# A change to a kernel

A Trainium2 kernel in raw Bass for eight cores. Each change is traced through the code before it is run; then its result is given, and at the end why.

## The inputs

From the reference program:

~~~python
kernel_name = 'mk_prb_d1_jaxref_2048_5848e3'
def setup_inputs(seed: int = 0):
    np.random.seed(seed)
    _w = jnp.asarray
    def _L0_attn_setup():
        import jax, jax.numpy as jnp
        import numpy as np
        HIDDEN = 2048
        NUM_HEADS = 16
        HEAD_DIM = HIDDEN // NUM_HEADS
        SCALE = HEAD_DIM ** (-0.5)
        key = jax.random.key(seed)
        ks = jax.random.split(key, 5)
        B, S = (2, 2048)
        init = HIDDEN ** (-0.5)
        return {'hidden_states': jax.random.normal(ks[0], (B, S, HIDDEN), dtype=jnp.float32), 'Wq': jax.random.normal(ks[1], (HIDDEN, HIDDEN), dtype=jnp.float32) * init, 'Wk': jax.random.normal(ks[2], (HIDDEN, HIDDEN), dtype=jnp.float32) * init, 'Wv': jax.random.normal(ks[3], (HIDDEN, HIDDEN), dtype=jnp.float32) * init, 'Wo': jax.random.normal(ks[4], (HIDDEN, HIDDEN), dtype=jnp.float32) * init}
    _L0_attn_in = _L0_attn_setup()
    def _L0_ffn_setup():
        import jax, jax.numpy as jnp
        import numpy as np
        B_, S, D = (4, 4096, 2048)
        OUT = 2048
        E, R = (8, 16)
        ALPHA = 32.0
        SCALING = ALPHA / R
        key = jax.random.key(seed)
        ks = jax.random.split(key, 6)
        x = jax.random.normal(ks[0], (B_, S, D), dtype=jnp.float32)
        W_base = jax.random.normal(ks[1], (OUT, D), dtype=jnp.float32) * D ** (-0.5)
        b_base = jax.random.normal(ks[2], (OUT,), dtype=jnp.float32) * 0.01
        router_W = jax.random.normal(ks[3], (E, D), dtype=jnp.float32) * D ** (-0.5)
        A = jax.random.normal(ks[4], (E, R, D), dtype=jnp.float32) * D ** (-0.5)
        Bw = jax.random.normal(ks[5], (E, OUT, R), dtype=jnp.float32) * 0.02
        return {'x': x, 'W_base': W_base, 'b_base': b_base, 'router_W': router_W, 'A': A, 'Bw': Bw}
    _L0_ffn_in = _L0_ffn_setup()
    _d = {
        "L0_attn_hidden_states": _L0_attn_in["hidden_states"],
        "L0_attn_Wq": _L0_attn_in["Wq"],
        "L0_attn_Wk": _L0_attn_in["Wk"],
        "L0_attn_Wv": _L0_attn_in["Wv"],
        "L0_attn_Wo": _L0_attn_in["Wo"],
        "L0_ffn_W_base": _L0_ffn_in["W_base"],
        "L0_ffn_b_base": _L0_ffn_in["b_base"],
        "L0_ffn_router_W": _L0_ffn_in["router_W"],
        "L0_ffn_A": _L0_ffn_in["A"],
        "L0_ffn_Bw": _L0_ffn_in["Bw"],
    }
    _x0 = _d["L0_attn_hidden_states"]
    _d["L0_attn_hidden_states"] = jax.random.normal(jax.random.fold_in(jax.random.key(seed), 1), (4, 2048, 2048), dtype=_x0.dtype)
    del _x0
    return _d
~~~

## The kernel

This version passes the check below. Parts that the changes do not touch are left out, as marked.

~~~python
import numpy as np
import ml_dtypes
import concourse.bass as bass
import concourse.mybir as mybir
from contextlib import ExitStack
from concourse.bass_utils import run_bass_kernel_spmd
F32 = mybir.dt.float32
BF16 = mybir.dt.bfloat16
AF = mybir.ActivationFunctionType
ALU = mybir.AluOpType
AX = mybir.AxisListType
D = 2048
S = 2048
SO = 1024
H = 16
E = 8
R = 16
NC_ = 16
TW = 256
NX = S // TW
XT = NC_ * TW
NT = S // 128
ER = E * R
AW = ER + E
WC = NC_ * 128
SCALE = 128.0 ** -0.5
SHIFT = -24.0
EPS = 1e-5
LAG = 3
NP = 5
BY_ROW = (5, 6, 7)
PRO = (("V", 0), ("V", 1), ("V", 2), ("V", 3), ("K", 0), ("Q", 0), ("V", 4), ("V", 5), ("V", 6), ("V", 7), ("K", 1),
       ("Q", 1), ("V", 8), ("V", 9), ("V", 10), ("V", 11), ("K", 2), ("V", 12), ("V", 13), ("V", 14), ("K", 3),
       ("V", 15))
def pro_evicted(m):
    n = sum(kind == "V" for kind, _ in PRO[:m + 1])
    return n, m + 1 - n
def slot_units(h):
    if h < 15:
        units = [("K", s, 16) for s in range(4)] + [("Q", s, 16) for s in range(2)]
        if h < 12:
            units += [("V", 4 * (h % 4) + i, 16) for i in range(4)]
        return units
    return [("A", t, 4) for t in range(8)] + [("B", 0, 16), ("T", 0, 2), ("B", 1, 16)]
def ticks_after(h, t):
    total = sum(u[2] for u in slot_units(h))
    steps = 15 if 12 <= h < 15 else 16
    return min(total, -(-total * (t + 1) // steps))
def units_ending(h, t):
    out, at = [], 0
    before = ticks_after(h, t - 1) if t > 0 else 0
    for i, u in enumerate(slot_units(h)):
        at += u[2]
        if before < at <= ticks_after(h, t):
            out.append(i)
    return out
UNITS_BEFORE = [sum(10 if k < 12 else 6 for k in range(h)) for h in range(16)]
def turn(h, t):
    return 16 * h + t + max(h - 1, 0) + (1 if h >= 1 and t >= 2 else 0)
def sum_turn(h):
    return 16 * (h + 1) + 2 + h if h < 15 else turn(15, 15) + 1
def build():
    nc = bass.Bass("TRN2", target_bir_lowering=False)
    x_d = nc.dram_tensor("x", [NX, 128, NC_, TW], F32, kind="ExternalInput").ap()
    wq_d = nc.dram_tensor("wq", [H, 128, WC], F32, kind="ExternalInput").ap()
    wk_d = nc.dram_tensor("wk", [H, 128, WC], F32, kind="ExternalInput").ap()
    wv_d = nc.dram_tensor("wv", [4, 4, 128, WC], F32, kind="ExternalInput").ap()
    wo_d = nc.dram_tensor("wo", [NC_, 128, WC], F32, kind="ExternalInput").ap()
    wb_d = nc.dram_tensor("wb", [NC_, 128, WC], F32, kind="ExternalInput").ap()
    aw_d = nc.dram_tensor("aw", [128, NC_ * AW], F32, kind="ExternalInput").ap()
    bw_d = nc.dram_tensor("bw", [ER, D], F32, kind="ExternalInput").ap()
    bb_d = nc.dram_tensor("bb", [128, NC_], F32, kind="ExternalInput").ap()
    eye_d = nc.dram_tensor("eye", [128, 128], BF16, kind="ExternalInput").ap()
    xt_d = nc.dram_tensor("xt", [len(BY_ROW), 128, 2, D], F32, kind="ExternalInput").ap()
    y_d = nc.dram_tensor("y", [D, SO], F32, kind="ExternalOutput").ap()
    with ExitStack() as top:
        EC = top.enter_context
        def sb(name, shape, dt):
            return EC(nc.sbuf_tensor(name, shape, dt))
        xn_s = sb("xn_s", [128, NX * XT], BF16)
        attn_s = sb("attn_s", [128, H * SO], BF16)
# ... lines 82 to 93 left out
        mean_s = sb("mean_s", [128, 128], BF16)
# ... lines 95 to 108 left out
        sq_s = attn_s[:, 0:2 * XT]
# ... lines 110 to 113 left out
        mb_s = scr[:, 6 * TW:8 * TW]
        rb_s = scr[:, 8 * TW:16 * TW]
        xt_s = (attn_s[:, 12 * 1024:16 * 1024], attn_s[:, XT:2 * XT])
        stg_s = v_s[:, 0:NT * 512].bitcast(F32)
        P0 = EC(nc.psum_tensor("P0", [128, 1024], F32))
        P1 = EC(nc.psum_tensor("P1", [128, 1024], F32))
        PAV = EC(nc.psum_tensor("PAV", [128, 1024], F32))
        PPJ = EC(nc.psum_tensor("PPJ", [128, 1024], F32))
        PS = (P0, P1)
        def bank(b):
            return (P0, P1, PAV, PPJ)[b // 2][:, (b % 2) * 512:(b % 2 + 1) * 512]
        def sem(name):
            return EC(nc.semaphore(name))
        d_x = [sem(f"d_x{i}") for i in range(2 * NX)]
        d_xt = [sem(f"d_xt{i}") for i in range(len(BY_ROW))]
        d_x2 = [sem(f"d_x2{i}") for i in range(4)]
        d_w0 = [sem(f"d_w0{i}") for i in range(2)]
        d_wv = [sem(f"d_wv{i}") for i in range(4)]
        d_wk = [sem(f"d_wk{i}") for i in range(2)]
        d_wq = [sem(f"d_wq{i}") for i in range(2)]
        d_wo = [sem(f"d_wo{i}") for i in range(8)]
        d_xr = [sem(f"d_xr{i}") for i in range(4)]
        d_y = [sem(f"d_y{i}") for i in range(4)]
        d_aw, d_bw, d_bb, d_eye = (sem(n) for n in ("d_aw", "d_bw", "d_bb", "d_eye"))
        s_bn, s_mv, s_dm, s_dr, s_c2, a_lt, a_rt, a_ac, a_mv = (
            sem(n) for n in ("s_bn", "s_mv", "s_dm", "s_dr", "s_c2", "a_lt", "a_rt", "a_ac", "a_mv"))
        s_const, s_mp, s_mean, s_cen, s_sp, s_r, s_kq, s_xn, s_ev, s_rt, s_coll, s_norm, s_y = (
            sem(n) for n in ("s_const", "s_mp", "s_mean", "s_cen", "s_sp", "s_r", "s_kq", "s_xn", "s_ev", "s_rt",
                             "s_coll", "s_norm", "s_y"))
        a_warm, a_sq, a_ln, a_rstd, a_ev, a_turn, a_rec = (
            sem(n) for n in ("a_warm", "a_sq", "a_ln", "a_rstd", "a_ev", "a_turn", "a_rec"))
        t_m1, t_m2, t_s1, t_s2, t_r, t_pro, t_unit, t_sc, t_av, t_sum, t_base, t_y = (
            sem(n) for n in ("t_m1", "t_m2", "t_s1", "t_s2", "t_r", "t_pro", "t_unit", "t_sc", "t_av", "t_sum",
                             "t_base", "t_y"))
        xn4 = xn_s[:].rearrange("p (t c k) -> p t c k", c=NC_, k=TW)
        def xslice(c, s):
            return xn4[:, 2 * s:2 * s + 2, c, :]
        def xtok(c, t):
            o = (t // 2) * XT + c * TW + (t % 2) * 128
            return xn_s[:, o:o + 128]
        def two(ap):
            return ap.rearrange("p (a b) -> p a b", b=TW)
        def wslot(i):
            return w_s[:, i * WC:(i + 1) * WC]
        def wk(h, c):
            return wslot(4 + 2 * (h % 2))[:, c * 128:(c + 1) * 128]
        def wq(h, c):
            return wslot(5 + 2 * (h % 2))[:, c * 128:(c + 1) * 128]
        def wv(c):
            return w_s[:, c * 512:(c + 1) * 512]
        def kbuf(h):
            return k_s[:, (h % 2) * S:(h % 2 + 1) * S]
        def qbuf(h):
            return q_s[:, (h % 2) * SO:(h % 2 + 1) * SO]
        def vbuf(g, t):
            o = ((g % 2) * NT + t) * 512
            return v_s[:, o:o + 512]
        def pbuf(i):
            return p_s[:, (i % NP) * SO:(i % NP + 1) * SO]
        def sumbuf(h):
            return sum_s[:, (h % 2) * SO:(h % 2 + 1) * SO]
        def ybank(u):
            return bank(((6, 7), (0, 1), (2, 3), (4, 5))[u // 2 % 4][u % 2])
        def xres(u):
            return stg_s[:, (u % 4) * 512:(u % 4 + 1) * 512]
        def yout(u):
            return stg_s[:, (4 + u % 4) * 512:(5 + u % 4) * 512]
        block = EC(nc.Block())
        @block.sync
        def _(e):
            e.dma_start(out=eye_s[:], in_=eye_d).then_inc(d_eye, 16)
            e.dma_start(out=bb_s[:], in_=bb_d).then_inc(d_bb, 16)
            for u in range(32):
                j, s = u // 2, u % 2
                if u == 0:
                    e.wait_ge(t_av, 16 * 12)
                if u >= 4:
                    e.wait_ge(s_y, u - 3)
                e.dma_start(out=two(xres(u)), in_=x_d[2 * s:2 * s + 2, :, j, :].rearrange("t p k -> p t k")
                            ).then_inc(d_xr[u % 4], 16)
        @block.gpsimd
        def _(e):
            def load_x(i):
                for half in range(2):
                    o = i * XT + half * (XT // 2)
                    e.dma_start(out=xn_s[:, o:o + XT // 2].rearrange("p (c k) -> p c k", k=TW),
                                in_=x_d[i, :, half * 8:half * 8 + 8, :]).then_inc(d_x[2 * i + half], 16)
            def load_wv(g):
                for part in range(4):
                    e.dma_start(out=wslot(part), in_=wv_d[g, part]).then_inc(d_wv[part], 16)
            def load_wkq(h):
                e.dma_start(out=wslot(4 + 2 * (h % 2)), in_=wk_d[h]).then_inc(d_wk[h % 2], 16)
                e.dma_start(out=wslot(5 + 2 * (h % 2)), in_=wq_d[h]).then_inc(d_wq[h % 2], 16)
            def load_wo(n):
                src = (wb_d, wo_d)[n % 2][n // 2]
                e.dma_start(out=wslot(n % 8), in_=src).then_inc(d_wo[n % 8], 16)
            load_x(0)
            load_x(1)
# ... lines 212 to 214 left out
            for part in range(1, 4):
                e.dma_start(out=wslot(part), in_=wv_d[0, part]).then_inc(d_wv[part], 16)
            load_wkq(0)
            for k in range(4):
                o = 2 * XT + k * (XT // 4)
                e.dma_start(out=xn_s[:, o:o + XT // 4].rearrange("p (c k) -> p c k", k=TW),
                            in_=x_d[2, :, 4 * k:4 * k + 4, :]).then_inc(d_x2[k], 16)
            load_x(3)
            load_x(4)
            for k, i in enumerate(BY_ROW):
# ... lines 225 to 257 left out
        def _(e):
# ... lines 259 to 263 left out
            e.memset(c_s[:, 2:3], 0.0).then_inc(s_const, 1)
            def xchunks(i, half):
                o = i * XT + half * (XT // 2)
                return xn_s[:, o:o + XT // 2].rearrange("p (c k) -> p c k", k=TW)
            def rows(buf, i):
                return buf[:, i * TW:(i + 1) * TW].unsqueeze(1).to_broadcast([128, NC_ // 2, TW])
            def mean_parts(i):
                e.wait_ge(t_m1, i - 2)
                if i >= 4:
                    e.wait_ge(t_m2, i)
                e.tensor_copy(mp_s[:, 0:TW], bank(0)[:, 0:TW]).then_inc(s_mp, 1)
                e.wait_ge(s_mp, 2 * i - 5)
                e.tensor_sub(mp_s[:, TW:2 * TW], bank(0)[:, 0:TW], mp_s[:, 0:TW]).then_inc(s_mp, 1)
            def centre(i):
                e.wait_ge(t_m2, i + 1)
                if i >= 2:
                    e.wait_ge(s_cen, 2 * i - 2)
                e.tensor_copy(mb_s[:, (i % 2) * TW:(i % 2 + 1) * TW], bank(1)[:, 0:TW]).then_inc(s_mean, 1)
                e.wait_ge(s_mean, i + 1)
                if i == 2:
                    for k in range(4):
                        part = xn_s[:, 2 * XT + k * (XT // 4):2 * XT + (k + 1) * (XT // 4)].rearrange(
                            "p (c k) -> p c k", k=TW)
                        e.tensor_sub(part, part, mb_s[:, 0:TW].unsqueeze(1).to_broadcast([128, 4, TW])
                                     ).then_inc(s_cen if k % 2 else s_c2, 1)
                    return
                for half in range(2):
                    if i in BY_ROW:
                        e.wait_ge(d_x[2 * i + half], 16)
                    e.tensor_sub(xchunks(i, half), xchunks(i, half), rows(mb_s, i % 2)).then_inc(s_cen, 1)
            def square_parts(i):
                e.wait_ge(t_s1, i + 1)
                if i >= 1:
                    e.wait_ge(t_s2, i)
                e.tensor_copy(sp_s[:, 0:TW], bank(2)[:, 0:TW]).then_inc(s_sp, 1)
                e.wait_ge(s_sp, 2 * i + 1)
                e.tensor_sub(sp_s[:, TW:2 * TW], bank(2)[:, 0:TW], sp_s[:, 0:TW]).then_inc(s_sp, 1)
            def by_token(i):
                e.wait_ge(t_r, i + 1)
                e.tensor_copy(r_s[:, 2 * i:2 * i + 2], bank(3)[:, TW:TW + 2]).then_inc(s_r, 1)
            def row_moments(i, k):
                n = BY_ROW.index(i)
                if k == 0:
                    e.wait_ge(d_xt[n], 16)
                if n >= 1:
                    e.wait_ge(s_mv, 2 * n)
                for j in range(4):
                    e.bn_stats(out=bn_s[:, (4 * k + j) * 6:(4 * k + j + 1) * 6],
                               in_=xt_s[n % 2][:, k * D + j * 512:k * D + (j + 1) * 512]).then_inc(s_bn, 1)
                e.wait_ge(s_bn, 8 * n + 4 * k + 4)
                o = 2 * (2 * n + k)
                e.bn_aggr(out=mv_s[:, o:o + 2], in_=bn_s[:, 24 * k:24 * k + 24]).then_inc(s_mv, 1)
# ... lines 316 to 331 left out
            def evict_kq(kind, s):
                m = PRO.index((kind, s))
                e.wait_ge(t_pro, m + 1)
                e.wait_ge(a_rstd, 2 * s + 2)
                dst = kbuf(0) if kind == "K" else qbuf(0)
                e.tensor_mul(dst[:, s * 512:(s + 1) * 512], bank(4 + m % 4), rb_s[:, s * 512:(s + 1) * 512]
                             ).then_inc(s_kq, 1)
            def scale(i):
                e.wait_ge(t_pro, (6, 6, 12, 12, 17, 17, 22, 22)[i])
                e.wait_ge(a_rstd, i + 1)
                if i not in BY_ROW:
                    e.wait_ge(a_sq, 2 * i + 2)
                e.wait_ge(s_cen, 2 * i + 2)
                for half in range(2):
                    e.tensor_mul(xchunks(i, half), xchunks(i, half), rows(rb_s, i)).then_inc(s_xn, 1)
            centre(0)
            centre(1)
            square_parts(0)
            square_parts(1)
            by_token(0)
            by_token(1)
            evict_kq("K", 0)
            evict_kq("Q", 0)
            centre(2)
            mean_parts(3)
            centre(3)
            square_parts(2)
            mean_parts(4)
            by_token(2)
            square_parts(3)
            centre(4)
# ... lines 363 to 385 left out
            def collapse(g):
                h, t = g // 16, g % 16
                e.wait_ge(a_turn, turn(h, t) + 1)
                if t == 0:
                    if h >= 2:
                        e.wait_ge(t_sum, h - 1)
                    e.tensor_copy(sumbuf(h), pbuf(g)).then_inc(s_coll, 1)
                else:
                    e.wait_ge(s_coll, g)
                    e.tensor_add(sumbuf(h), sumbuf(h), pbuf(g)).then_inc(s_coll, 1)
            def normalise(h):
                e.wait_ge(a_rec, h + 1)
                e.wait_ge(t_av, 16 * (h + 1))
                e.tensor_mul(attn_s[:, h * SO:(h + 1) * SO], PAV[:], rec_s[:]).then_inc(s_norm, 1)
# ... lines 400 to 441 left out
            for u in range(31):
                j = u // 2
                e.wait_ge(t_y, u + 1)
                e.wait_ge(d_xr[u % 4], 16 * (u // 4 + 1))
                if u >= 4:
                    e.wait_ge(d_y[u % 4], 16 * (u // 4))
                e.scalar_tensor_tensor(yout(u), ybank(u), bb_s[:, j:j + 1], xres(u),
                                       ALU.add, ALU.add).then_inc(s_y, 1)
            for half in range(2):
                part = slice(half * TW, (half + 1) * TW)
                e.wait_ge(t_y, 32 + half)
                if half == 0:
                    e.wait_ge(d_xr[3], 16 * 8)
                    e.wait_ge(d_y[3], 16 * 7)
                e.scalar_tensor_tensor(yout(31)[:, part], ybank(31 + half)[:, 0:TW], bb_s[:, 15:16],
                                       xres(31)[:, part], ALU.add, ALU.add).then_inc(s_y, 1)
        @block.scalar
        def _(e):
            e.wait_ge(s_const, 1)
            e.activation(warm_s[:], c_s[:, 2:3], AF.Exp, bias=c_s[:, 2:3]).then_inc(a_warm, 1)
            def square(i):
                for half in range(2):
                    e.wait_ge(s_cen, 2 * i + half + 1)
                    if i >= 2:
                        e.wait_ge(t_s1, i - 1)
                    o, q = i * XT + half * (XT // 2), (i % 2) * XT + half * (XT // 2)
                    e.activation(sq_s[:, q:q + XT // 2], xn_s[:, o:o + XT // 2], AF.Square,
                                 bias=c_s[:, 2:3]).then_inc(a_sq, 1)
            def rstd(i):
                e.wait_ge(t_s2, i + 1)
                if i >= 1:
                    e.wait_ge(a_rstd, i)
                e.activation(ln_s, bank(3)[:, 0:TW], AF.Ln, bias=c_s[:, 1:2]).then_inc(a_ln, 1)
                e.wait_ge(a_ln, i + 1)
                e.activation(rb_s[:, i * TW:(i + 1) * TW], ln_s, AF.Exp, bias=c_s[:, 2:3],
                             scale=-0.5).then_inc(a_rstd, 1)
            def last_row_moments():
                rows, o = xt_s[0][:, D:2 * D], 2 * (2 * 2 + 1)
                e.wait_ge(d_xt[2], 16)
                e.activation(rows, rows, AF.Copy, accum_out=ac_s[:, 0:1]).then_inc(a_ac, 1)
                e.wait_ge(a_ac, 1)
                e.activation(mv_s[:, o:o + 1], ac_s[:, 0:1], AF.Copy, scale=1.0 / D).then_inc(a_ac, 1)
                e.activation(ac_s[:, 1:2], ac_s[:, 0:1], AF.Copy, scale=-1.0 / D).then_inc(a_ac, 1)
                e.wait_ge(a_ac, 3)
                e.activation(rows, rows, AF.Square, bias=ac_s[:, 1:2], accum_out=ac_s[:, 2:3]).then_inc(a_ac, 1)
                e.wait_ge(a_ac, 4)
                e.activation(mv_s[:, o + 1:o + 2], ac_s[:, 2:3], AF.Copy, scale=1.0 / D).then_inc(a_mv, 1)
            def row_rstd(i):
                n = BY_ROW.index(i)
                e.wait_ge(s_mv, 2 * n + 1 if i == 7 else 2 * n + 2)
                if i == 7:
                    e.wait_ge(a_mv, 1)
                if n >= 1:
                    e.wait_ge(a_rt, n)
                e.activation(lt_s[:], mv_s[:, 4 * n:4 * n + 4].rearrange("p (k v) -> p k v", v=2)[:, :, 1], AF.Ln,
                             bias=c_s[:, 1:2]).then_inc(a_lt, 1)
                e.wait_ge(a_lt, n + 1)
                e.activation(r_s[:, 2 * i:2 * i + 2], lt_s[:], AF.Exp, bias=c_s[:, 2:3], scale=-0.5).then_inc(a_rt, 1)
            def spread_rstd(i):
                e.wait_ge(t_s2, i + 1)
                e.activation(rb_s[:, i * TW:(i + 1) * TW], bank(2)[:, 0:TW], AF.Copy).then_inc(a_rstd, 1)
            def evict_v(*tiles):
                for t in tiles:
                    m = PRO.index(("V", t))
                    e.wait_ge(t_pro, m + 1)
                    if t // 2 not in BY_ROW:
                        e.wait_ge(s_r, t // 2 + 1)
                    else:
                        e.wait_ge(a_rt, BY_ROW.index(t // 2) + 1)
                    e.activation(vbuf(0, t), bank(4 + m % 4), AF.Copy, scale=r_s[:, t:t + 1]).then_inc(a_ev, 1)
# ... lines 512 to 535 left out
            def recip(h):
                e.wait_ge(t_sum, h + 1)
                if h >= 1:
                    e.wait_ge(s_norm, h)
                e.activation(rec_s[:], PS[sum_turn(h) % 2][:], AF.Ln, bias=c_s[:, 2:3]).then_inc(a_turn, 1)
                e.wait_ge(a_turn, sum_turn(h) + 1)
                e.activation(rec_s[:], rec_s[:], AF.Exp, bias=c_s[:, 2:3], scale=-1.0).then_inc(a_rec, 1)
# ... lines 543 to 567 left out
        def _(e):
            e.wait_ge(s_const, 1)
            def quarter(out, c):
                return out[32 * (c % 4):32 * (c % 4) + 32, 0:TW]
            def spin(n):
                for _ in range(n):
                    e.matmul(bank(7)[:, 0:128], lhsT=ones_s[:], rhs=ones_s[:], start=True, stop=True)
            def mean_whole(i):
                if i >= 1:
                    e.wait_ge(s_mean, i)
                for c in range(NC_):
                    if i == 1 and c == 8:
                        spin(20)
                    if i == 2 and c % 4 == 0:
                        e.wait_ge(d_x2[c // 4], 16)
                    if i < 2 and c % 8 == 0:
                        e.wait_ge(d_x[2 * i + c // 8], 16)
                    last = e.matmul(bank(1)[:, 0:TW], lhsT=mean_s[:], rhs=xn4[:, i, c, :],
                                    start=(c == 0), stop=(c == NC_ - 1))
                last.then_inc(t_m2, 1)
            def mean_parts(i):
                if i >= 4:
                    e.wait_ge(s_mp, 2)
                for c in range(NC_):
                    if c % 8 == 0:
                        e.wait_ge(d_x[2 * i + c // 8], 16)
                    last = e.matmul(quarter(bank(0), c), lhsT=mean_s[:, 0:32], rhs=xn4[:, i, c, :],
                                    start=(c < 4), stop=(c >= NC_ - 4), tile_position=(0, 32 * (c % 4)))
                last.then_inc(t_m1, 1)
            def mean(i):
                e.wait_ge(s_mean, i)
                for k in range(2):
                    e.wait_ge(s_mp, 2 * (i - 3) + k + 1)
                    last = e.matmul(bank(1)[:, 0:TW], lhsT=comb_s[:], rhs=mp_s[:, k * TW:(k + 1) * TW],
                                    start=(k == 0), stop=(k == 1))
                last.then_inc(t_m2, 1)
            def square_parts(i):
                if i >= 1:
                    e.wait_ge(s_sp, 2 * i)
                for c in range(NC_):
                    if c % 8 == 0:
                        e.wait_ge(a_sq, 2 * i + c // 8 + 1)
                    o = (i % 2) * XT + c * TW
                    last = e.matmul(quarter(bank(2), c), lhsT=mean_s[:, 0:32], rhs=sq_s[:, o:o + TW],
                                    start=(c < 4), stop=(c >= NC_ - 4), tile_position=(0, 32 * (c % 4)))
                last.then_inc(t_s1, 1)
            def variance(i):
                if i >= 1:
                    e.wait_ge(a_ln, i)
                    e.wait_ge(s_r, i)
                for k in range(2):
                    e.wait_ge(s_sp, 2 * i + k + 1)
                    last = e.matmul(bank(3)[:, 0:TW], lhsT=comb_s[:], rhs=sp_s[:, k * TW:(k + 1) * TW],
                                    start=(k == 0), stop=(k == 1))
                last.then_inc(t_s2, 1)
            def by_token(i):
                e.wait_ge(a_rstd, i + 1)
                for k in range(2):
                    o = i * TW + k * 128
                    last = e.matmul(bank(3)[:, TW + k:TW + k + 1], lhsT=rb_s[0:1, o:o + 128], rhs=ones_s[0:1, 0:1],
                                    start=True, stop=True)
                last.then_inc(t_r, 1)
            def spread(i):
                n = BY_ROW.index(i)
                e.wait_ge(s_mean, i)
                e.wait_ge(s_dm, 2 * n + 2)
                e.matmul(bank(1)[:, 0:TW], lhsT=ones_s[:], rhs=dm_s[:], start=True, stop=True).then_inc(t_m2, 1)
                if n == 0:
                    e.wait_ge(s_sp, 10)
                else:
                    e.wait_ge(a_rstd, i)
                e.wait_ge(s_dr, 2 * n + 2)
                e.matmul(bank(2)[:, 0:TW], lhsT=ones_s[:], rhs=dr_s[:], start=True, stop=True).then_inc(t_s2, 1)
            def pro_bank(m):
                if m >= 4:
                    v, kq = pro_evicted(m - 4)
                    if PRO[m - 4][0] == "V":
                        e.wait_ge(a_ev, v)
                    else:
                        e.wait_ge(s_kq, kq)
                return bank(4 + m % 4)
            def pro_v(t):
                out = pro_bank(PRO.index(("V", t)))
                for c in range(NC_):
                    if t in (4, 5) and c % 8 == 0:
                        e.wait_ge(s_c2, c // 8 + 1)
                    if t in (4, 5) and c % 8 == 4:
                        e.wait_ge(s_cen, 5 + c // 8)
                    if t not in (4, 5) and c % 8 == 0:
                        e.wait_ge(s_cen, 2 * (t // 2) + c // 8 + 1)
                    last = e.matmul(out, lhsT=xtok(c, t), rhs=wv(c), start=(c == 0), stop=(c == NC_ - 1))
                    if c == NC_ - 1:
                        last.then_inc(t_pro, 1)
                    if c == 7:
                        yield
            def pro_kq(kind, s):
                out = pro_bank(PRO.index((kind, s)))
                e.wait_ge(s_cen, 4 * s + 4)
                w = wk if kind == "K" else wq
                for c in range(NC_):
                    last = e.matmul(two(out), lhsT=w(0, c), rhs=xslice(c, s), start=(c == 0), stop=(c == NC_ - 1))
                    if c == NC_ - 1:
                        last.then_inc(t_pro, 1)
                    if c == 7:
                        yield
            def both(unit):
                for _ in unit:
                    pass
# ... lines 676 to 705 left out
            both(pro_kq("K", 0))
            by_token(1)
            e.wait_ge(d_wq[0], 16)
            both(pro_kq("Q", 0))
            mean_whole(2)
            both(pro_v(4))
            mean_parts(3)
            unit = pro_v(5)
            next(unit)
            mean(3)
            both(unit)
            square_parts(2)
            unit = pro_v(6)
            next(unit)
            variance(2)
            both(unit)
            mean_parts(4)
            unit = pro_v(7)
            next(unit)
# ... lines 725 to 758 left out
            def base(j, s, out):
                n = 2 * j
                e.wait_ge(d_wo[n % 8], 16 * (n // 8 + 1))
                for c in range(NC_):
                    last = e.matmul(two(out), lhsT=wslot(n % 8)[:, c * 128:(c + 1) * 128], rhs=xslice(c, s),
                                    start=(c == 0), stop=False)
                    if c == NC_ - 1 and s == 1:
                        last.then_inc(t_base, 1)
                    yield
            def fill(h):
                for i, (kind, idx, _) in enumerate(slot_units(h)):
                    n = UNITS_BEFORE[h] + (8 if kind == "T" else i)
                    if kind == "B":
                        e.wait_ge(s_ev, UNITS_BEFORE[15] + 7 + 2 * idx)
                        yield from base(0, idx, ybank(idx))
                        continue
# ... lines 775 to 779 left out
                    if kind == "K":
                        if idx == 0:
                            e.wait_ge(d_wk[(h + 1) % 2], 16 * ((h + 1) // 2 + 1))
                        if h == 0:
                            e.wait_ge(s_xn, 4 * idx + 4)
                        for c in range(NC_):
                            last = e.matmul(two(out), lhsT=wk(h + 1, c), rhs=xslice(c, idx),
                                            start=(c == 0), stop=(c == NC_ - 1))
                            if c == NC_ - 1:
                                last.then_inc(t_unit, 1)
                            yield
                    if kind == "Q":
                        if idx == 0:
                            e.wait_ge(d_wq[(h + 1) % 2], 16 * ((h + 1) // 2 + 1))
                        for c in range(NC_):
                            last = e.matmul(two(out), lhsT=wq(h + 1, c), rhs=xslice(c, idx),
                                            start=(c == 0), stop=(c == NC_ - 1))
                            if c == NC_ - 1:
                                last.then_inc(t_unit, 1)
                            yield
                    if kind == "V":
                        if idx == 0:
                            for part in range(4):
                                e.wait_ge(d_wv[part], 16 * (h // 4 + (1 if part == 0 else 2)))
                        for c in range(NC_):
                            last = e.matmul(out, lhsT=xtok(c, idx), rhs=wv(c), start=(c == 0), stop=(c == NC_ - 1))
# ... lines 806 to 828 left out
            def scores(h, t):
                if t == 0:
                    if h == 0:
                        e.wait_ge(s_kq, 6)
                        e.wait_ge(s_mean, NX)
                    else:
                        e.wait_ge(s_ev, UNITS_BEFORE[h - 1] + 6)
                if turn(h, t) == 1:
# ... lines 837 to 859 left out
            def row_sums(h):
                e.wait_ge(s_coll, 16 * (h + 1))
                e.wait_ge(a_turn, sum_turn(h) - 1)
                for s in range(2):
                    last = e.matmul(PS[sum_turn(h) % 2][:, s * 512:(s + 1) * 512], lhsT=ones_s[:],
                                    rhs=sumbuf(h)[:, s * 512:(s + 1) * 512], start=True, stop=True)
                last.then_inc(t_sum, 1)
# ... lines 867 to 911 left out
            for half in range(2):
                e.wait_ge(s_y, 24 + half)
                out = ybank(31 + half)[:, 0:TW]
                o = SO - 2 * TW + half * TW
                for c in range(NC_):
                    e.matmul(out, lhsT=wslot(30 % 8)[:, c * 128:(c + 1) * 128], rhs=xn4[:, 2 + half, c, :],
                             start=(c == 0), stop=False)
                e.matmul(out, lhsT=bw_s[:, 15 * 128:16 * 128], rhs=ht_s[:, o:o + TW], start=False, stop=False)
                for h in range(H):
                    last = e.matmul(out, lhsT=wslot(31 % 8)[:, h * 128:(h + 1) * 128],
# ... lines 922 to 924 left out
def _heads(w):
    w = np.asarray(w, np.float32).reshape(NC_, 128, NC_, 128)
    return np.ascontiguousarray(w.transpose(0, 3, 2, 1)).reshape(NC_, 128, WC)
def kernel(L0_attn_hidden_states, L0_attn_Wq, L0_attn_Wk, L0_attn_Wv,
# ... lines 929 to 931 left out
    B = x.shape[0]
# ... lines 933 to 947 left out
    for core in range(2 * B):
        b, g = divmod(core, 2)
        seq = np.roll(x[b], -g * SO, axis=0)
        m = dict(shared)
        m["xt"] = np.ascontiguousarray(np.stack([seq[i * TW:(i + 1) * TW].reshape(2, 128, D).transpose(1, 0, 2)
                                                 for i in BY_ROW]))
        m["x"] = np.ascontiguousarray(seq.reshape(NX, TW, NC_, 128).transpose(0, 3, 2, 1))
        in_maps.append(m)
    nc = build()
    res = run_bass_kernel_spmd(nc, in_maps, core_ids=list(range(2 * B)))
    out = np.empty((B, S, D), dtype=np.float32)
    for core in range(2 * B):
# ... lines 960 to 963 left out
~~~

## The check

Each version is built for the chip and then run in the instruction-level simulator with its race detector on. The run must end, and the outputs must be finite and agree with the reference within bounds. A version can fail by a data race, a semaphore race, a deadlock, NaN or inf, wrong values, a read of memory that it has not written, or a refusal by the build. The simulator fills memory that was never written with NaN and refuses most reads of bytes that still belong to an earlier tile.

## Change 1, to the kernel above

~~~diff
--- before.py
+++ after.py
@@ -28,6 +28,7 @@
 EPS = 1e-5
 LAG = 3
 NP = 5
+SPLIT = (2, 3)
 BY_ROW = (5, 6, 7)
 PRO = (("V", 0), ("V", 1), ("V", 2), ("V", 3), ("K", 0), ("Q", 0), ("V", 4), ("V", 5), ("V", 6), ("V", 7), ("K", 1),
        ("Q", 1), ("V", 8), ("V", 9), ("V", 10), ("V", 11), ("K", 2), ("V", 12), ("V", 13), ("V", 14), ("K", 3),
@@ -55,13 +56,15 @@
             out.append(i)
     return out
 UNITS_BEFORE = [sum(10 if k < 12 else 6 for k in range(h)) for h in range(16)]
+def means_before(i):
+    return i + sum(k < i for k in SPLIT)
 def turn(h, t):
     return 16 * h + t + max(h - 1, 0) + (1 if h >= 1 and t >= 2 else 0)
 def sum_turn(h):
     return 16 * (h + 1) + 2 + h if h < 15 else turn(15, 15) + 1
 def build():
     nc = bass.Bass("TRN2", target_bir_lowering=False)
-    x_d = nc.dram_tensor("x", [NX, 128, NC_, TW], F32, kind="ExternalInput").ap()
+    x_d = nc.dram_tensor("x", [NX, 128, XT], F32, kind="ExternalInput").ap()
     wq_d = nc.dram_tensor("wq", [H, 128, WC], F32, kind="ExternalInput").ap()
     wk_d = nc.dram_tensor("wk", [H, 128, WC], F32, kind="ExternalInput").ap()
     wv_d = nc.dram_tensor("wv", [4, 4, 128, WC], F32, kind="ExternalInput").ap()
@@ -126,7 +129,6 @@
             return EC(nc.semaphore(name))
         d_x = [sem(f"d_x{i}") for i in range(2 * NX)]
         d_xt = [sem(f"d_xt{i}") for i in range(len(BY_ROW))]
-        d_x2 = [sem(f"d_x2{i}") for i in range(4)]
         d_w0 = [sem(f"d_w0{i}") for i in range(2)]
         d_wv = [sem(f"d_wv{i}") for i in range(4)]
         d_wk = [sem(f"d_wk{i}") for i in range(2)]
@@ -147,12 +149,19 @@
                              "t_base", "t_y"))
         xn4 = xn_s[:].rearrange("p (t c k) -> p t c k", c=NC_, k=TW)
         def xslice(c, s):
+            if s == 1:
+                return xn_s[:, 2 * XT:4 * XT].rearrange("p (t c k) -> p t c k", c=NC_, k=128)[:, :, c, :]
             return xn4[:, 2 * s:2 * s + 2, c, :]
+        def pair(buf, o, c):
+            return buf[:, o:o + XT].rearrange("p (t c k) -> p t c k", c=NC_, k=128)[:, :, c, :]
         def xtok(c, t):
+            if t // 2 in SPLIT:
+                o = t * (XT // 2) + c * 128
+                return xn_s[:, o:o + 128]
             o = (t // 2) * XT + c * TW + (t % 2) * 128
             return xn_s[:, o:o + 128]
-        def two(ap):
-            return ap.rearrange("p (a b) -> p a b", b=TW)
+        def two(ap, s=0):
+            return ap.rearrange("p (a b) -> p a b", b=128 if s == 1 else TW)
         def wslot(i):
             return w_s[:, i * WC:(i + 1) * WC]
         def wk(h, c):
@@ -189,15 +198,21 @@
                     e.wait_ge(t_av, 16 * 12)
                 if u >= 4:
                     e.wait_ge(s_y, u - 3)
-                e.dma_start(out=two(xres(u)), in_=x_d[2 * s:2 * s + 2, :, j, :].rearrange("t p k -> p t k")
-                            ).then_inc(d_xr[u % 4], 16)
+                if s == 0:
+                    src = x_d[0:2, :, j * TW:(j + 1) * TW].rearrange("t p k -> p t k")
+                    e.dma_start(out=two(xres(u)), in_=src).then_inc(d_xr[u % 4], 16)
+                else:
+                    for i in SPLIT:
+                        src = x_d[i].rearrange("p (h w) -> p h w", h=2)[:, :, j * 128:(j + 1) * 128]
+                        dst = xres(u)[:, (i - 2) * TW:(i - 1) * TW].rearrange("p (h k) -> p h k", h=2)
+                        e.dma_start(out=dst, in_=src).then_inc(d_xr[u % 4], 16)
         @block.gpsimd
         def _(e):
             def load_x(i):
                 for half in range(2):
                     o = i * XT + half * (XT // 2)
-                    e.dma_start(out=xn_s[:, o:o + XT // 2].rearrange("p (c k) -> p c k", k=TW),
-                                in_=x_d[i, :, half * 8:half * 8 + 8, :]).then_inc(d_x[2 * i + half], 16)
+                    e.dma_start(out=xn_s[:, o:o + XT // 2], in_=x_d[i, :, half * (XT // 2):(half + 1) * (XT // 2)]
+                                ).then_inc(d_x[2 * i + half], 16)
             def load_wv(g):
                 for part in range(4):
                     e.dma_start(out=wslot(part), in_=wv_d[g, part]).then_inc(d_wv[part], 16)
@@ -215,10 +230,7 @@
             for part in range(1, 4):
                 e.dma_start(out=wslot(part), in_=wv_d[0, part]).then_inc(d_wv[part], 16)
             load_wkq(0)
-            for k in range(4):
-                o = 2 * XT + k * (XT // 4)
-                e.dma_start(out=xn_s[:, o:o + XT // 4].rearrange("p (c k) -> p c k", k=TW),
-                            in_=x_d[2, :, 4 * k:4 * k + 4, :]).then_inc(d_x2[k], 16)
+            load_x(2)
             load_x(3)
             load_x(4)
             for k, i in enumerate(BY_ROW):
@@ -264,33 +276,37 @@
             e.memset(c_s[:, 2:3], 0.0).then_inc(s_const, 1)
             def xchunks(i, half):
                 o = i * XT + half * (XT // 2)
+                if i in SPLIT:
+                    return xn_s[:, o:o + XT // 2].rearrange("p (c k) -> p c k", k=128)
                 return xn_s[:, o:o + XT // 2].rearrange("p (c k) -> p c k", k=TW)
             def rows(buf, i):
                 return buf[:, i * TW:(i + 1) * TW].unsqueeze(1).to_broadcast([128, NC_ // 2, TW])
+            def token_rows(buf, t, n):
+                return buf[:, t * 128:(t + 1) * 128].unsqueeze(1).to_broadcast([128, n, 128])
             def mean_parts(i):
-                e.wait_ge(t_m1, i - 2)
-                if i >= 4:
-                    e.wait_ge(t_m2, i)
+                e.wait_ge(t_m1, 1)
                 e.tensor_copy(mp_s[:, 0:TW], bank(0)[:, 0:TW]).then_inc(s_mp, 1)
-                e.wait_ge(s_mp, 2 * i - 5)
+                e.wait_ge(s_mp, 1)
                 e.tensor_sub(mp_s[:, TW:2 * TW], bank(0)[:, 0:TW], mp_s[:, 0:TW]).then_inc(s_mp, 1)
             def centre(i):
-                e.wait_ge(t_m2, i + 1)
-                if i >= 2:
-                    e.wait_ge(s_cen, 2 * i - 2)
+                e.wait_ge(t_m2, means_before(i) + 1)
+                if i >= 4:
+                    e.wait_ge(s_cen, 2 * i)
                 e.tensor_copy(mb_s[:, (i % 2) * TW:(i % 2 + 1) * TW], bank(1)[:, 0:TW]).then_inc(s_mean, 1)
-                e.wait_ge(s_mean, i + 1)
-                if i == 2:
-                    for k in range(4):
-                        part = xn_s[:, 2 * XT + k * (XT // 4):2 * XT + (k + 1) * (XT // 4)].rearrange(
-                            "p (c k) -> p c k", k=TW)
-                        e.tensor_sub(part, part, mb_s[:, 0:TW].unsqueeze(1).to_broadcast([128, 4, TW])
-                                     ).then_inc(s_cen if k % 2 else s_c2, 1)
-                    return
+                e.wait_ge(s_mean, means_before(i) + 1)
                 for half in range(2):
                     if i in BY_ROW:
                         e.wait_ge(d_x[2 * i + half], 16)
                     e.tensor_sub(xchunks(i, half), xchunks(i, half), rows(mb_s, i % 2)).then_inc(s_cen, 1)
+            def centre_tokens(t):
+                e.wait_ge(t_m2, t - 1)
+                e.wait_ge(s_cen, 4)
+                e.tensor_copy(mb_s[:, (t % 4) * 128:(t % 4 + 1) * 128], bank(1)[:, 0:128]).then_inc(s_mean, 1)
+                e.wait_ge(s_mean, t - 1)
+                for k in range(2):
+                    o = t * (XT // 2) + k * (XT // 4)
+                    part = xn_s[:, o:o + XT // 4].rearrange("p (c k) -> p c k", k=128)
+                    e.tensor_sub(part, part, token_rows(mb_s, t % 4, 8)).then_inc(s_cen if k else s_c2, 1)
             def square_parts(i):
                 e.wait_ge(t_s1, i + 1)
                 if i >= 1:
@@ -343,7 +359,8 @@
                     e.wait_ge(a_sq, 2 * i + 2)
                 e.wait_ge(s_cen, 2 * i + 2)
                 for half in range(2):
-                    e.tensor_mul(xchunks(i, half), xchunks(i, half), rows(rb_s, i)).then_inc(s_xn, 1)
+                    by = token_rows(rb_s, 2 * i + half, NC_) if i in SPLIT else rows(rb_s, i)
+                    e.tensor_mul(xchunks(i, half), xchunks(i, half), by).then_inc(s_xn, 1)
             centre(0)
             centre(1)
             square_parts(0)
@@ -351,11 +368,12 @@
             by_token(0)
             by_token(1)
             evict_kq("K", 0)
+            centre_tokens(4)
             evict_kq("Q", 0)
-            centre(2)
-            mean_parts(3)
-            centre(3)
+            centre_tokens(5)
+            centre_tokens(6)
             square_parts(2)
+            centre_tokens(7)
             mean_parts(4)
             by_token(2)
             square_parts(3)
@@ -442,7 +460,7 @@
             for u in range(31):
                 j = u // 2
                 e.wait_ge(t_y, u + 1)
-                e.wait_ge(d_xr[u % 4], 16 * (u // 4 + 1))
+                e.wait_ge(d_xr[u % 4], 16 * (1 + u % 2) * (u // 4 + 1))
                 if u >= 4:
                     e.wait_ge(d_y[u % 4], 16 * (u // 4))
                 e.scalar_tensor_tensor(yout(u), ybank(u), bb_s[:, j:j + 1], xres(u),
@@ -451,7 +469,7 @@
                 part = slice(half * TW, (half + 1) * TW)
                 e.wait_ge(t_y, 32 + half)
                 if half == 0:
-                    e.wait_ge(d_xr[3], 16 * 8)
+                    e.wait_ge(d_xr[3], 32 * 8)
                     e.wait_ge(d_y[3], 16 * 7)
                 e.scalar_tensor_tensor(yout(31)[:, part], ybank(31 + half)[:, 0:TW], bb_s[:, 15:16],
                                        xres(31)[:, part], ALU.add, ALU.add).then_inc(s_y, 1)
@@ -578,16 +596,19 @@
                 for c in range(NC_):
                     if i == 1 and c == 8:
                         spin(20)
-                    if i == 2 and c % 4 == 0:
-                        e.wait_ge(d_x2[c // 4], 16)
-                    if i < 2 and c % 8 == 0:
+                    if c % 8 == 0:
                         e.wait_ge(d_x[2 * i + c // 8], 16)
                     last = e.matmul(bank(1)[:, 0:TW], lhsT=mean_s[:], rhs=xn4[:, i, c, :],
                                     start=(c == 0), stop=(c == NC_ - 1))
                 last.then_inc(t_m2, 1)
+            def mean_tokens(t):
+                e.wait_ge(s_mean, t - 2)
+                e.wait_ge(d_x[t], 16)
+                for c in range(NC_):
+                    last = e.matmul(bank(1)[:, 0:128], lhsT=mean_s[:], rhs=xtok(c, t),
+                                    start=(c == 0), stop=(c == NC_ - 1))
+                last.then_inc(t_m2, 1)
             def mean_parts(i):
-                if i >= 4:
-                    e.wait_ge(s_mp, 2)
                 for c in range(NC_):
                     if c % 8 == 0:
                         e.wait_ge(d_x[2 * i + c // 8], 16)
@@ -595,9 +616,9 @@
                                     start=(c < 4), stop=(c >= NC_ - 4), tile_position=(0, 32 * (c % 4)))
                 last.then_inc(t_m1, 1)
             def mean(i):
-                e.wait_ge(s_mean, i)
+                e.wait_ge(s_mean, means_before(i))
                 for k in range(2):
-                    e.wait_ge(s_mp, 2 * (i - 3) + k + 1)
+                    e.wait_ge(s_mp, k + 1)
                     last = e.matmul(bank(1)[:, 0:TW], lhsT=comb_s[:], rhs=mp_s[:, k * TW:(k + 1) * TW],
                                     start=(k == 0), stop=(k == 1))
                 last.then_inc(t_m2, 1)
@@ -606,9 +627,12 @@
                     e.wait_ge(s_sp, 2 * i)
                 for c in range(NC_):
                     if c % 8 == 0:
-                        e.wait_ge(a_sq, 2 * i + c // 8 + 1)
+                        e.wait_ge(a_sq, 2 * i + (2 if i in SPLIT else c // 8 + 1))
                     o = (i % 2) * XT + c * TW
-                    last = e.matmul(quarter(bank(2), c), lhsT=mean_s[:, 0:32], rhs=sq_s[:, o:o + TW],
+                    out, src = quarter(bank(2), c), sq_s[:, o:o + TW]
+                    if i in SPLIT:
+                        out, src = out.rearrange("p (a b) -> p a b", b=128), pair(sq_s, (i % 2) * XT, c)
+                    last = e.matmul(out, lhsT=mean_s[:, 0:32], rhs=src,
                                     start=(c < 4), stop=(c >= NC_ - 4), tile_position=(0, 32 * (c % 4)))
                 last.then_inc(t_s1, 1)
             def variance(i):
@@ -629,7 +653,7 @@
                 last.then_inc(t_r, 1)
             def spread(i):
                 n = BY_ROW.index(i)
-                e.wait_ge(s_mean, i)
+                e.wait_ge(s_mean, means_before(i))
                 e.wait_ge(s_dm, 2 * n + 2)
                 e.matmul(bank(1)[:, 0:TW], lhsT=ones_s[:], rhs=dm_s[:], start=True, stop=True).then_inc(t_m2, 1)
                 if n == 0:
@@ -649,11 +673,11 @@
             def pro_v(t):
                 out = pro_bank(PRO.index(("V", t)))
                 for c in range(NC_):
-                    if t in (4, 5) and c % 8 == 0:
-                        e.wait_ge(s_c2, c // 8 + 1)
-                    if t in (4, 5) and c % 8 == 4:
-                        e.wait_ge(s_cen, 5 + c // 8)
-                    if t not in (4, 5) and c % 8 == 0:
+                    if t // 2 in SPLIT and c == 0:
+                        e.wait_ge(s_c2, t - 3)
+                    if t // 2 in SPLIT and c == 8:
+                        e.wait_ge(s_cen, t + 1)
+                    if t // 2 not in SPLIT and c % 8 == 0:
                         e.wait_ge(s_cen, 2 * (t // 2) + c // 8 + 1)
                     last = e.matmul(out, lhsT=xtok(c, t), rhs=wv(c), start=(c == 0), stop=(c == NC_ - 1))
                     if c == NC_ - 1:
@@ -665,7 +689,7 @@
                 e.wait_ge(s_cen, 4 * s + 4)
                 w = wk if kind == "K" else wq
                 for c in range(NC_):
-                    last = e.matmul(two(out), lhsT=w(0, c), rhs=xslice(c, s), start=(c == 0), stop=(c == NC_ - 1))
+                    last = e.matmul(two(out, s), lhsT=w(0, c), rhs=xslice(c, s), start=(c == 0), stop=(c == NC_ - 1))
                     if c == NC_ - 1:
                         last.then_inc(t_pro, 1)
                     if c == 7:
@@ -706,18 +730,23 @@
             both(pro_kq("K", 0))
             by_token(1)
             e.wait_ge(d_wq[0], 16)
-            both(pro_kq("Q", 0))
-            mean_whole(2)
-            both(pro_v(4))
-            mean_parts(3)
+            unit = pro_kq("Q", 0)
+            next(unit)
+            mean_tokens(4)
+            both(unit)
+            unit = pro_v(4)
+            next(unit)
+            mean_tokens(5)
+            both(unit)
             unit = pro_v(5)
             next(unit)
-            mean(3)
+            mean_tokens(6)
             both(unit)
             square_parts(2)
             unit = pro_v(6)
             next(unit)
             variance(2)
+            mean_tokens(7)
             both(unit)
             mean_parts(4)
             unit = pro_v(7)
@@ -760,7 +789,7 @@
                 n = 2 * j
                 e.wait_ge(d_wo[n % 8], 16 * (n // 8 + 1))
                 for c in range(NC_):
-                    last = e.matmul(two(out), lhsT=wslot(n % 8)[:, c * 128:(c + 1) * 128], rhs=xslice(c, s),
+                    last = e.matmul(two(out, s), lhsT=wslot(n % 8)[:, c * 128:(c + 1) * 128], rhs=xslice(c, s),
                                     start=(c == 0), stop=False)
                     if c == NC_ - 1 and s == 1:
                         last.then_inc(t_base, 1)
@@ -783,7 +812,7 @@
                         if h == 0:
                             e.wait_ge(s_xn, 4 * idx + 4)
                         for c in range(NC_):
-                            last = e.matmul(two(out), lhsT=wk(h + 1, c), rhs=xslice(c, idx),
+                            last = e.matmul(two(out, idx), lhsT=wk(h + 1, c), rhs=xslice(c, idx),
                                             start=(c == 0), stop=(c == NC_ - 1))
                             if c == NC_ - 1:
                                 last.then_inc(t_unit, 1)
@@ -792,7 +821,7 @@
                         if idx == 0:
                             e.wait_ge(d_wq[(h + 1) % 2], 16 * ((h + 1) // 2 + 1))
                         for c in range(NC_):
-                            last = e.matmul(two(out), lhsT=wq(h + 1, c), rhs=xslice(c, idx),
+                            last = e.matmul(two(out, idx), lhsT=wq(h + 1, c), rhs=xslice(c, idx),
                                             start=(c == 0), stop=(c == NC_ - 1))
                             if c == NC_ - 1:
                                 last.then_inc(t_unit, 1)
@@ -830,7 +859,7 @@
                 if t == 0:
                     if h == 0:
                         e.wait_ge(s_kq, 6)
-                        e.wait_ge(s_mean, NX)
+                        e.wait_ge(s_mean, means_before(NX))
                     else:
                         e.wait_ge(s_ev, UNITS_BEFORE[h - 1] + 6)
                 if turn(h, t) == 1:
@@ -914,8 +943,8 @@
                 out = ybank(31 + half)[:, 0:TW]
                 o = SO - 2 * TW + half * TW
                 for c in range(NC_):
-                    e.matmul(out, lhsT=wslot(30 % 8)[:, c * 128:(c + 1) * 128], rhs=xn4[:, 2 + half, c, :],
-                             start=(c == 0), stop=False)
+                    e.matmul(out.rearrange("p (a b) -> p a b", b=128), lhsT=wslot(30 % 8)[:, c * 128:(c + 1) * 128],
+                             rhs=pair(xn_s, (2 + half) * XT, c), start=(c == 0), stop=False)
                 e.matmul(out, lhsT=bw_s[:, 15 * 128:16 * 128], rhs=ht_s[:, o:o + TW], start=False, stop=False)
                 for h in range(H):
                     last = e.matmul(out, lhsT=wslot(31 % 8)[:, h * 128:(h + 1) * 128],
@@ -951,7 +980,10 @@
         m = dict(shared)
         m["xt"] = np.ascontiguousarray(np.stack([seq[i * TW:(i + 1) * TW].reshape(2, 128, D).transpose(1, 0, 2)
                                                  for i in BY_ROW]))
-        m["x"] = np.ascontiguousarray(seq.reshape(NX, TW, NC_, 128).transpose(0, 3, 2, 1))
+        tiles = np.ascontiguousarray(seq.reshape(NX, TW, NC_, 128).transpose(0, 3, 2, 1)).reshape(NX, 128, XT)
+        for i in SPLIT:
+            tiles[i] = tiles[i].reshape(128, NC_, 2, 128).transpose(0, 2, 1, 3).reshape(128, XT)
+        m["x"] = tiles
         in_maps.append(m)
     nc = build()
     res = run_bass_kernel_spmd(nc, in_maps, core_ids=list(range(2 * B)))
~~~

### Trace

**1. Diff in order.**
- `SPLIT`, `means_before`: new counts for `t_m2` and `s_mean`.
- `x_d` becomes `[NX,128,XT]`; `d_x2` goes.
- `xslice`, `pair`, `xtok`, `two`: views of `xn_s` for tiles 2 and 3.
- Sync: two DMAs per odd `u` on `d_xr[u % 4]`. Gpsimd: flat `load_x`, `load_x(2)` on `d_x[4]`, `d_x[5]`.
- Vector: `xchunks`, `token_rows`, `mean_parts`, `centre`, `centre_tokens`, `scale`, call order, `d_xr` thresholds.
- Tensor: `mean_whole`, `mean_tokens` (bank 1), `mean_parts`, `mean`, `square_parts` (bank 2), `spread`, `pro_v`, `pro_kq`, call order, `base`, `fill`, `scores`, tail.
- Host: tiles 2 and 3 reordered.

**2. Layout.** The host turns `(128, NC_, 2, 128)` into `(128, 2, NC_, 128)`, so a split tile is [half, chunk, token]. `xtok(c, 5)` starts at 5*2048 + c*128, which is tile 2 (8192) plus half 1 (2048) plus chunk c. `xslice(c, 1)` views 8192:16384 as 4 x 16 x 128 and takes `[:, :, c, :]`, giving [128, 4, 128], tokens 512..1023 in order. `two(out, 1)` is [128, 4, 128] over 512 columns, matching shape and order. The callers `pro_kq`, `base`, K fill and Q fill all pass `s` or `idx`. For s of 0, 2 or 3 both views keep 2 x 256. The tail's `pair(xn_s, (2 + half) * XT, c)` is [128, 2, 128] against `out` split by 128. The views agree. `tiles[i]` is assigned from a reshape of a transposed view, which is a copy, so it does not overwrite its own source.

**3. Are the loads awaited under the right name?** `load_x(2)` raises `d_x[4]` for half 0 and `d_x[5]` for half 1; `load_x(3)` raises `d_x[6]`, `d_x[7]`. A half is now one 128-token tile, and `e.wait_ge(d_x[t], 16)` uses t = 4..7, exactly those. The load casts F32 to BF16 and is issued from GpSimd, the queue that may cast. The residual DMAs on sync are F32 to F32.

**4. Residuals.** For u=1, tiles i=2 and i=3 write `xres(1)` columns 0:256 and 256:512; each source is `[128, 2, 128]` at chunk j. The two DMAs share `d_xr[1]`. The Trainium skill's DMA page warns that a partial count on a shared semaphore does not tell which transfer landed. The wait is `16 * (1 + u % 2) * (u // 4 + 1)`: u=1 gives 32, u=5 gives 64, u=29 gives 256. Each is the full sum of everything issued so far, and u=5's DMAs are issued only after `e.wait_ge(s_y, u - 3)`, hence after u=1 was consumed. For u=31 the wait is `32 * 8` = 256, eight odd-slot trips of 32. Even u stays at 16 per trip. No partial count is used.

**5. Mean counters.** `t_m2`: whole 0 and 1 give 2, tokens 4..7 give 3..6, `mean(4)` gives 7, spreads 5..7 give 8..10. `centre_tokens(t)` waits t-1: 3, 4, 5, 6. `centre(4)` waits `means_before(4)+1` = 7; `centre(7)` waits 10. `s_mean` advances the same way: `mean_tokens(4)` waits 2, `mean_tokens(7)` waits 5, `mean(4)` waits 6, `spread(5)` waits 7, `scores` waits 10. So bank 1 is rewritten only after the previous copy out of it finished, and no PE write meets a vector read there. `start=(c == 0)` clears bank 1 only, and the interrupted Q0, V4, V5, V6 groups sit in banks 4 to 7.

**6. Is `mb_s` overwritten early?** `centre_tokens` writes columns (t%4)*128. Tiles 4, 5 overwrite centre(0)'s row and 6, 7 centre(1)'s; `e.wait_ge(s_cen, 4)` covers both. `centre(4)` rewrites 0:256 after `s_cen` reaches 8, that is after the second subtract of tile 7. First subtracts count on `s_c2`; each precedes a counted one on the strict FIFO vector queue. The readback after the copy waits `s_mean` at t-1, its own increment.

**7. Centre consumers.** `s_cen`: 4 after tiles 0 and 1, then 5, 6, 7, 8; `s_c2`: 1..4. `pro_v(4)` waits `s_c2` 1 at c=0 (chunks 0..7) and `s_cen` 5 at c=8; `pro_v(7)` waits 4 and 8. Scalar `square(2)` half 0 waits 5 and reads columns 8192:10240, all of token tile 4; half 1 waits 6, tile 5. Half 0's chunks 0..7 are announced only on `s_c2`. Is that a hole? The subtract on chunks 8..15 follows on the same in-order vector queue, and its increment is what `square` awaits, so the earlier one is finished.

**8. Squares.** A split tile needs both halves for any chunk; the wait is now `2 * i + 2`: 6 for tile 2, 8 for tile 3. Output [32, 2, 128] matches `pair(sq_s, ...)`, and tokens remain in natural order, so `rb_s` and `by_token` are unaffected. `scale` takes `rb_s[:, t*128...]` with t = 2i+half, broadcast over 16 chunks, which fits `xchunks` [128, 16, 128].

**9. Cycle search over the new order.** PE: Q0 half, mean 4, Q0 rest, V4 half, mean 5, V4 rest, V5 half, mean 6, V5 rest, squares 2, V6 half, variance 2, mean 7, V6 rest, parts 4. Vector: evict K0, centre 4, evict Q0, centre 5, centre 6, parts of squares 2, centre 7, mean parts 4.
- V4's `s_c2` 1 needs mean 4, issued before. mean 5 needs the copy in centre 4.
- V5 at c=8 needs `s_cen` 6, from centre 5, behind evict Q0, whose `t_pro` 6 precedes V4.
- squares 2 needs `a_sq` 6, from centre 4 and 5. variance 2 needs `s_sp` 5 and 6, ahead of centre 7 on the vector queue. mean 7 needs only `s_mean` 5.
- V6 asks `s_c2` 3 and `s_cen` 7, both from centre 6. V7 asks 4 and 8, from centre 7, whose mean is already issued.
- Scalar's order is partly unseen; `square(3)` needs centre 7, which never needs `rstd(2)`, so either order of those two proceeds.

No cycle appears.

**10. Parts path.** Only tile 4 uses it now: `t_m1` 1, `s_mp` 1 and 2, `mean(4)` waits 1 and 2. The dropped `s_mp` 2 and `t_m2` waits guarded reuse after tile 3, whose parts are gone.

**11. Unseen lines.** `diagonals`, part of `fill` (the "A" units) and the rest of the prologue are partly left out; an old index on `t_m2`, `s_mp` or `s_mean`, or a direct `xn4` read, could hide there. No printed line shows such an index, or a direct `xn4` read of a split tile.

**12. Forecast.** All traced counts and layouts agree. The riskiest new access is scalar's read of token tile 4 while half its centring counts on `s_c2`; `e.wait_ge(s_cen, 2 * i + half + 1)` closes it through vector order. A pass is expected, with remaining doubt on the unseen lines, chiefly a stale count that would give a data race.

Verdict before the run: it passes the check (chance of passing: 82 in 100).

### Result

The version passed the check. It also gave the right result on a Trainium2 chip.

## Why change 1 passed

A near version failed with a data race:

~~~text
RaceCondition: Single-core race (core 0)
READ(attn_s) without proper synchronization with prior op WRITE(attn_s) which is Activation instruction #15, but this READ is only synchronized with Activation instructions through #14.
Prior Instruction I-1934 : ACT Activation out=[dt.bfloat16@attn_s_set+2048:[[16384, 128], [1, 2048]]] in=[dt.bfloat16@xn_s_set+10240:[[32768, 128], [1, 2048]], dt.float32@c_s_set+2:[[3, 128], [1, 1]], 1, 0] func=ActivationFunctionType.Square  update:S[a_sq]++1
[cut]
~~~

From that version to this one:

~~~diff
--- before.py
+++ after.py
@@ -628,5 +628,5 @@
                 for c in range(NC_):
                     if c % 8 == 0:
-                        e.wait_ge(a_sq, 2 * i + c // 8 + 1)
+                        e.wait_ge(a_sq, 2 * i + (2 if i in SPLIT else c // 8 + 1))
                     o = (i % 2) * XT + c * TW
                     out, src = quarter(bank(2), c), sq_s[:, o:o + TW]
~~~

The easiest place to break was the tensor engine's `square_parts(i)` for a split tile. The rule comes from the code: a reader must be ordered after every writer of the columns that it reads. In tiles 2 and 3 a half is now one 128-token tile with all 16 chunks, so `pair(sq_s, (i % 2) * XT, c)` takes 128 columns from each half for every chunk, c = 0 included. The scalar engine's `square(i)` still writes half by half and raises `a_sq` once per half.

The passing line waits `2 * i + (2 if i in SPLIT else c // 8 + 1)`: 6 for tile 2 and 8 for tile 3, before c = 0. The near version waited `2 * i + c // 8 + 1`, so 5 at c = 0 of tile 2. The message fits that. The write is Activation #15, I-1934, a Square from `xn_s` at 10240 into `attn_s` at 2048, which is tile 2's second half and the sixth `a_sq` increment. The read was ordered only through #14, the fifth. The message as shown does not print the reader; it is likely the first squares matmul of tile 2.

In the kernel before the change a chunk's 256 columns lay within one half, so `c // 8 + 1` was enough there. The simulator passed this version, and the chip run, reported separately, gave the right result.

The trace in hindsight. The forecast was right. Step 8 decided it: any chunk of a split tile needs both halves, with waits of 6 and 8; the near version's message confirms the one for tile 2. Step 12 instead named the `s_c2` read as riskiest; the shown failure lies at step 8's wait.

Two statements are false. Step 1 calls all four helpers views of `xn_s`, but `two` splits a PSUM bank or a residual slot, and `pair` is also used on `sq_s`. Step 9 says "mean 7 needs only `s_mean` 5"; `mean_tokens(7)` also waits `d_x[7]` at 16. No printed line makes that load wait for the vector work there, so no cycle shows.

Step 9's scalar order and all of step 11 rested on left-out lines. The pass settles the doubt about a stale count on `t_m2`, `s_mp` or `s_mean`, for the simulator's check.

To carry over. When a tile's layout changes so that a half means other tokens rather than other chunks, recheck each per-half wait against the columns each reader's view now spans.
